# A change to a kernel

A Trainium2 kernel in raw Bass. Each change is traced through the code before it is run; then its result is given, and at the end why.

## The inputs

From the reference program:

~~~python
kernel_name = 'mk_vit_tower_cls_d1_tok_img256_r4_7a7680'
~~~

The reference program's inputs, by name, type and shape:

~~~text
x: float32 [8, 64, 64, 64]
cls_tok: float32 [1, 1, 64]
L0_tok_conv1_w: float32 [16, 64]
L0_tok_conv1_b: float32 [16]
L0_tok_bn_gamma: float32 [16]
L0_tok_bn_beta: float32 [16]
L0_tok_bn_mean: float32 [16]
L0_tok_bn_var: float32 [16]
L0_tok_conv2_w: float32 [9, 16]
L0_tok_conv2_b: float32 [9]
L0_attn_W_Q: float32 [64, 64]
L0_attn_W_K: float32 [64, 64]
L0_attn_W_V: float32 [64, 64]
L0_ffn_attention_mask: float32 [8, 1, 1, 1024]
L0_ffn_wr: float32 [64, 1]
L0_ffn_br: float32 [1]
L0_ffn_w1: float32 [64, 256]
L0_ffn_b1: float32 [256]
L0_ffn_w2: float32 [256, 64]
L0_ffn_b2: float32 [64]
~~~

## The kernel

This version passes the check below. Parts that the changes do not touch are left out, as marked.

~~~python
from contextlib import ExitStack
import concourse.bass as bass
import numpy as np
from concourse import mybir
B, C, H, W = 8, 64, 64, 64
NPAIR = B // 2
CR = C // 4
TAPS = 9
SEQ = C * H + 1
D = W
CH = C * H // 128
HID = 4 * D
GAMMA = 0.96875
SCALE_BASE = 512.0
EPS = 1e-5
TOPK = max(1, int(0.5 * SEQ)) - 1
HS, WS = 5, 16
# ... lines 18 to 21 left out
ROWS_PER_CONV = 512 // W
NCONV = H // ROWS_PER_CONV
NSLOT = CH // 2
NFILL = CH // 4
NQ = CH // 2
NH = HID // 128
LQ, CQ = 4, CH // 4
LR, CP = 8, CH // 8
COLS = CH + 1
VRING, QRING, PRING = 4, 3, 8
# ... lines 32 to 38 stand in the diff
        CONST[name] = (at, at + n)
        at += n
    return at
NCONST = _layout()
def small_constants():
    c = np.zeros((128, NCONST), np.float32)
    def put(name, rows, a):
        s, e = CONST[name]
# ... lines 47 to 55 stand in the diff
        for rw in range(3):
            r0 = 64 * u + rw * YROW
            ym[r0:r0 + YROW] = (np.arange(W) % WS % 3 == rw)
    put("ymask", 128, ym)
    tm = np.zeros((PR * PC, HS, WS))
    sel = np.zeros((27, 3, PR * PC))
# ... lines 62 to 69 left out
    put("tmask", PR * PC, tm)
    put("sel", 27, sel)
    bl = np.zeros((27, 128))
# ... lines 73 to 75 left out
    put("blocks", 27, bl)
    put("rep", TAPS, np.tile(np.eye(TAPS), 3))
    sp = np.zeros((CR, 128))
    one = np.zeros((128, 1))
    for u in range(2):
        for rw in range(3):
            for k in range(CR):
                sp[k, 64 * u + rw * YROW + k] = 1
            one[64 * u + rw * YROW + CR] = 1
    put("spread", CR, sp)
    put("onerow", 128, one)
    v = np.ones((128, 2, COLS))
    v[1:, :, 0] = 0
    put("valid", 128, v)
    put("digits", 128, np.tile(np.arange(1.0, 8.0), (128, 1)))
    return c
def position_tables():
    f = np.float32
    inv_freq = (f(1.0) / np.power(f(10000.0), np.arange(0, D, 2, dtype=f) / f(D))).astype(f)
    pos = (1 + np.arange(CH * 128)).astype(f)
    ang = (pos[:, None] * inv_freq[None, :]).astype(f).astype(np.float64)
    base = ((np.arange(0, D, 2, dtype=f) + f(0.4 * D)) / f(1.4 * D)).astype(np.float64)
    scale = base[None, :] ** (pos[:, None].astype(np.float64) / SCALE_BASE)
    step = (np.arange(CH * 128) % 256 + 1.0)[:, None]
    q = scale * GAMMA ** (step + 256 * (step <= 128))
# ... lines 101 to 108 stand in the diff
    bf16 = mybir.dt.bfloat16
    fp32, i32, u32 = mybir.dt.float32, mybir.dt.int32, mybir.dt.uint32
    ALU, ACT, AX = mybir.AluOpType, mybir.ActivationFunctionType, mybir.AxisListType
    with ExitStack() as ctx:
        def sb(name, shape, dt=fp32):
            return ctx.enter_context(nc.sbuf_tensor(name, shape, dt))
        def sem(name):
            return ctx.enter_context(nc.semaphore(name))
        h_dram = nc.dram_tensor("h_scratch", [B, C * H * W], fp32, kind="Internal").ap()
        cst = sb("cst", [128, NCONST])
        def const(name, rows=128):
            s, e = CONST[name]
            return cst[0:rows, s:e]
        trig = sb("trig", [128, 2, CH, 64])
        wqkv = sb("wqkv", [128, 3, D])
        wproj = sb("wproj", [128, 2, 3, 32])
        wrt = sb("wrt", [D, 1])
        wr_b = sb("wr_b", [128, D])
        w1t = sb("w1t", [128, HID])
        w2t = sb("w2t", [128, NH, D])
        b1t = sb("b1t", [128, NH])
        b2t = sb("b2t", [128, D])
        b2_split = sb("b2_split", [128, D], bf16)
# ... lines 132 to 136 left out
        c2bd = sb("c2bd", [27, 128])
        bnp = sb("bnp", [128, 5])
        bns = sb("bns", [128, 4])
        bn3 = sb("bn3", [128, 2, 3])
# ... lines 141 to 147 stand in the diff
        y3 = sb("y3", [128, H, W])
        patch = sb("patch", [128, 2, WB, 128])
        taps = sb("taps", [128, 2, 2, HS, W])
        strip = sb("strip", [128, 4, HS, W])
        X = sb("X", [128, 2, CH, D])
        xn = sb("xn", [128, CH, 2, D])
        base = sb("base", [128, 2, CH, D])
        yraw = sb("yraw", [128, 2, CH, D])
        xT = sb("xT", [128, CH, 128])
        sq = sb("sq", [128, CH, D])
        st = sb("st", [128, LQ, 5, 2 * CQ])
        def quarter(a, q):
            return a[:, CQ * q:CQ * q + CQ, :, :].rearrange("p c u d -> p u c d") if a is xn \
                else a[:, :, CQ * q:CQ * q + CQ, :]
        def piece(a, r):
            return a[:, :, CP * r:CP * r + CP, :]
        def squares(kind, q):
            if kind:
                return quarter(yraw, q)
            return sq[:, 2 * CQ * (q % 2):2 * CQ * (q % 2) + 2 * CQ, :].rearrange("p (u c) d -> p u c d", u=2)
        def stat(q, n):
            return st[:, q, n, :].rearrange("p (u c) -> p u c", u=2)
        def each_feature(a):
            return a.unsqueeze(3).broadcast_to([128, 2, CQ, D])
        terms = sb("terms", [128, 4, 512])
        t1, t2 = (terms[:, :, :].rearrange("p (r t) n -> p r t n", t=2)[:, :, n, :] for n in range(2))
        qk = sb("qk", [128, 2, 512])
        def reached(k):
# ... lines 176 to 182 stand in the diff
        cl = sb("cl", [1, 832])
        crow, cxn, ctmp, cqkv, ck, ch2, cxn2, cy, cbase, czz = (cl[:, a:b] for a, b in (
            (0, 64), (64, 128), (128, 192), (192, 384), (384, 448), (448, 512), (512, 576), (576, 640),
            (640, 704), (704, 832)))
# ... lines 187 to 189 left out
        wt = sb("wt", [128, 2, COLS])
        wraw = sb("wraw", [128, 2, CH])
        key = sb("key", [128, 2, 2, COLS], i32)
        hi = sb("hi", [128, 2, COLS])
        lo = sb("lo", [128, 2, COLS])
        cmp = sb("cmp", [128, 2, COLS])
        tie = sb("tie", [128, 2, COLS], bf16)
        part = sb("part", [128, 14], bf16)
        need = sb("need", [128, 2])
        wsel = sb("wsel", [128, 2, COLS])
        rank = sb("rank", [128, 2, COLS])
        cmp2 = rank
        pa = ctx.enter_context(nc.psum_tensor("pa", [128, 2, 512], fp32))
        banks = ctx.enter_context(nc.psum_tensor("banks", [128, 6, 512], fp32))
        ps, pv, pt = banks[:, 0:5, :], banks[:, 4, :], banks[:, 5, :]
        retained = ps[:, 2:5:2, 0:128].rearrange("p u (c d) -> p u c d", c=2)
# ... lines 206 to 209 left out
        s_load, s_cload, s_tab = sem("weights_loaded"), sem("conv_weights_loaded"), sem("tables_loaded")
        s_x, s_out = sem("image_loaded"), sem("stored")
        s_x_first = sem("first_half_image_loaded")
        s_xl = [sem(f"tokens_loaded{q}") for q in range(LQ)]
        s_strip = [sem(f"strip_stored{n}") for n in range(4)]
        s_setup, s_gen_w, s_bn3 = sem("setup_step"), sem("tap_weights_ready"), sem("bn_by_column_class_ready")
        s_pad, s_blk = sem("image_padding_zero"), sem("image_cut")
        s_memz, s_zero = sem("weights_zeroed"), sem("tiles_zeroed")
        s_conv = sem("conv1_done")
        s_y3 = sem("y3_ready")
        s_pt, s_patch = sem("patch_transposed"), sem("patch_ready")
        s_gen, s_taps = sem("taps_made"), sem("taps_masked")
        s_app, s_strd = sem("involution_done"), sem("strip_ready")
        s_sum, s_mean, s_cent, s_sq, s_ss, s_var, s_rstd, s_norm = (sem("ln_" + n) for n in (
            "sum", "mean", "centred", "squared", "square_sum", "variance", "rstd", "normed"))
        s_base = sem("base_ready")
        s_xt, s_xte = sem("tokens_transposed"), sem("xT_ready")
        s_qkv, s_rot, s_qk, s_v = sem("qkv_done"), sem("rotated"), sem("qk_ready"), sem("v_ready")
        s_tr, s_qkt, s_u, s_state = sem("qk_transposed"), sem("qkt_ready"), sem("kv_done"), sem("state_ready")
        s_sc, s_ret, s_o, s_h2 = sem("scores_done"), sem("ret_ready"), sem("retention_done"), sem("h2_ready")
        s_prod, s_w = sem("router_products"), sem("router_sums")
        s_cmp, s_cnt, s_chain = sem("count_asked"), sem("count_done"), sem("router_step")
        s_hid, s_gelu, s_y, s_yev = sem("hidden_done"), sem("gelu_done"), sem("ffn_done"), sem("ffn_read")
        s_split = sem("bias_split_step")
        s_mul, s_fin, s_cls = sem("ffn_weighted"), sem("result_ready"), sem("cls_result_ready")
        counting = [s_x, *s_xl, s_out, *s_strip, s_blk, s_conv, s_y3, s_pt, s_patch, s_gen, s_taps, s_app,
                    s_strd, s_sum, s_mean, s_cent, s_sq, s_ss, s_var, s_rstd, s_norm, s_base, s_xt, s_xte, s_qkv,
                    s_rot, s_qk, s_v, s_tr, s_qkt, s_u, s_state, s_sc, s_ret, s_o, s_h2, s_prod, s_w, s_cmp, s_cnt,
                    s_chain, s_hid, s_gelu, s_y, s_yev, s_mul, s_fin, s_cls]
        def at(j, per_pair, n):
            return 1 + max(pair(j) * per_pair + n, 0)
        def is_last(j):
            return pair(j) == NPAIR - 1
        def router_bank(j, n):
            return pa[:, 0, :] if n < NEARLY and not is_last(j) else pt
        def projected(j, t):
            return slot_view(ps[:, 0:2, :] if t == 0 and pair(j) > 0 else pa[:, :, :])
# ... lines 247 to 250 left out
            k = asked_at_once(n)
            return router_bank(j, n)[:, 28:28 + 2 * k].rearrange("p (u k) -> p u k", k=k)
        def choices(j, n):
            at0 = 48 + 16 * (n % 2)
# ... lines 255 to 260 stand in the diff
            return choices(j, n)[:, :, 0:1].rearrange("p u k -> p (u k)")
        def pair(j):
            return j[0] + j[1]
        def rows(g):
# ... lines 265 to 278 left out
        AHEAD = 7
        CONV_AHEAD = 5
        FIRST_AHEAD = 2
        STEP_FILLS = {2 * n - 3: n for n in range(2, NFILL)}
# ... lines 283 to 289 stand in the diff
            for i in range(NPAIR - 1):
                retention((i, 0))
                involution((i, 1))
                ffn((i, 0), True)
            retention((NPAIR - 1, 0))
            ffn((NPAIR - 1, 0), False)
        @block.sync
        def _(sp):
            loads = [0]
            def load(dst, src):
                loads[0] += 1
                sp.dma_start(dst, src).then_inc(s_load, 16)
            def load_image(j, halves=(0, 1)):
                sp.wait_ge(s_ss, at((j[0], j[1] - 1), NORMS, LQ))
                for n in halves:
                    dst = yraw[:, 0, :, :] if n == 1 and pair(j) == 0 else sq
                    if dst is sq:
                        sp.wait_ge(s_blk, at(j, 2, n))
                    src = x[bass.ds(pair(j) * 2, 2), :, H // 2 * n:H // 2 * (n + 1), :]
                    signal = s_x_first if n == 0 and pair(j) == 0 else s_x
                    sp.dma_start(dst[:, :, :], src.rearrange("b c h w -> (b c) h w")).then_inc(signal, 16)
                    if signal is s_x_first:
                        for i, a in enumerate((conv1_b, bn_mean, bn_gamma, bn_beta)):
                            sp.dma_start(bn5[:, i:i + 1], a.rearrange("(p a) -> p a", a=1)).then_inc(s_cload, 16)
            def store_strips(j):
                for g in range(NG):
                    nh = rows(g)
                    sp.wait_ge(s_strd, at(j, NG, g + 1))
                    dst = h_dram[bass.ds(pair(j) * 2, 2), :].rearrange("b (c n) -> (b c) n", c=C)
                    sp.dma_start(dst[:, g * HS * W:(g * HS + nh) * W],
                                 strip[:, g % 4, 0:nh, :].rearrange("p h w -> p (h w)")).then_inc(s_strip[g % 4], 16)
            def load_tokens(j):
                for n in range(4):
                    per = 16 * len(range(n, NG, 4))
# ... lines 324 to 340 stand in the diff
                for n, a in enumerate((W_Q, W_K, W_V)):
                    load(wqkv[hs, n, :], a)
                load(w1t[hs, :], w1)
            load(w2t[:, :, :], w2.rearrange("(h p) d -> p h d", p=128))
# ... lines 345 to 352 left out
            for n in range(2):
                sp.dma_start(trig[:, n, :, :], tables[n, :, :, :]).then_inc(s_tab, 16)
            def first():
                store_strips((0, 0))
                load_tokens((0, 0))
            def ffn(j, more):
                if more:
                    load_tokens((j[0], j[1] + 1))
                    if not is_last((j[0], j[1] + 1)):
                        load_image((j[0], j[1] + 2), halves=(0,))
                store_result(j)
            def retention(j):
                if not is_last(j):
                    load_image((j[0], j[1] + 1), halves=(1,) if pair(j) else (0, 1))
            walk(first, retention, store_strips, ffn)
            sp.wait_ge(s_out, at((0, NPAIR), NSTORED, 0))
        @block.gpsimd
        def _(pool):
            def centre(j, kind, q):
                m = LQ * kind + q
                pool.wait_ge(s_mean, at(j, NORMS, m + 1))
                pool.wait_ge(s_xt, at(j, 2 * NFILL, NFILL * (kind - 1) + NFILL // LQ * (q + 1)))
                nc.gpsimd.tensor_tensor(quarter(xn, q), quarter(X, q), each_feature(stat(q, 1)),
                                        ALU.subtract).then_inc(s_cent, 1)
            def root(j, kind, q):
                pool.wait_ge(s_var, at(j, NORMS, LQ * kind + q + 1))
                nc.gpsimd.tensor_tensor(st[:, q, 4, :], st[:, q, 3, :], half[:, 0:2 * CQ], ALU.pow).then_inc(s_rstd, 1)
            def normalise(j, kind, q):
                pool.wait_ge(s_rstd, at(j, NORMS, LQ * kind + q + 1))
                nc.gpsimd.tensor_tensor(quarter(xn, q), quarter(xn, q), each_feature(stat(q, 4)),
                                        ALU.mult).then_inc(s_norm, 1)
            def router_product(j, q):
                pool.wait_ge(s_cent, at(j, NORMS, LQ + q + 1))
                pool.wait_ge(s_fin, at(j, LR, 0))
                nc.gpsimd.tensor_tensor(quarter(base, q), quarter(xn, q),
                                        wr_b[:, :].unsqueeze(1).unsqueeze(1).broadcast_to([128, 2, CQ, D]),
                                        ALU.mult).then_inc(s_prod, 1)
            def base_quarter(j, q):
                pool.wait_ge(s_norm, at(j, NORMS, LQ + q + 1))
                pool.wait_ge(s_w, at(j, LQ, LQ))
                nc.gpsimd.tensor_tensor(quarter(base, q), quarter(X, q), quarter(xn, q), ALU.add).then_inc(s_base, 1)
            def keys_made(j):
                pool.wait_ge(s_chain, at(j, NCHAIN, NKEYS))
            def add_terms(j, t):
                pool.wait_ge(s_rot, at(j, NSLOT, t + 1))
                pool.wait_ge(s_u, at(j, NSLOT, t - 1))
# ... lines 399 to 401 left out
                nc.gpsimd.tensor_tensor(o[:, :, 1, :, :], a[:, :, 1, :, :], b[:, :, 0, :, :], ALU.add).then_inc(s_qk, 1)
# ... lines 403 to 413 left out
            def first():
# ... lines 415 to 472 left out
        def _(act):
            def cut_image(j, n, b):
# ... lines 475 to 483 left out
                src = yraw[:, 0, :, :] if n == 1 and pair(j) == 0 else sq
# ... lines 485 to 488 left out
            def relus(j, ns=range(NCONV)):
                for n in ns:
                    act.wait_ge(s_conv, at(j, NCONV, n + 1))
                    r0 = n * ROWS_PER_CONV
                    src = pa[:, n % 2, :].rearrange("p (g w) -> p g w", w=WS)
                    dst = y3[:, r0:r0 + ROWS_PER_CONV, :].rearrange("p h (b w) -> p (h b) w", w=WS)
# ... lines 495 to 498 left out
            def involution(j, norm2=True):
                ahead = CONV_AHEAD if norm2 else FIRST_AHEAD
                relus(j, range(ahead))
                for g in range(NG + 1):
                    if norm2 and g == 1:
                        square((j[0], j[1] - 1), 1, 3)
                    if g < NG:
                        K = (rows(g) + 2) * PC
# ... lines 507 to 514 left out
                    if g >= 1:
# ... lines 516 to 525 left out
                        nc.scalar.activation(strip[:, q % 4, 0:nh, :].rearrange("p h w -> p (h w)"),
                                             ps[:, 2 + q % 2, 0:nh * W], ACT.Copy).then_inc(s_strd, 1)
            def square(j, kind, q):
                m = LQ * kind + q
                act.wait_ge(s_cent, at(j, NORMS, m + 1))
                if kind:
                    act.wait_ge(s_out, at(j, NSTORED, 0))
# ... lines 533 to 536 left out
            def read_v(j, t):
                act.wait_ge(s_rot, at(j, NSLOT, t + 1))
                act.wait_ge(s_o, at(j, NSLOT, t - VRING + 1))
                nc.scalar.activation(V[:, t % VRING, :, :].rearrange("p c (g n) -> p g c n", g=4),
                                     projected(j, t)[:, :, 2, :, :], ACT.Copy).then_inc(s_v, 1)
# ... lines 542 to 549 left out
            def retention(j):
                for k in range(NSLOT + 1):
# ... lines 552 to 558 left out
                    if k >= 1:
                        t = k - 1
                        act.wait_ge(s_tr, at(j, NSLOT, t + 1))
                        act.wait_ge(s_o, at(j, NSLOT, t - QRING + 1))
                        nc.scalar.activation(QKT[:, t % QRING, :, :, :].rearrange("p c a l -> p (c a l)"),
                                             pt[:, :], ACT.Copy).then_inc(s_qkt, 1)
# ... lines 565 to 569 left out
            def ffn(j, more):
                for k in range(NQ + 1):
# ... lines 572 to 575 left out
                    if k < NQ:
                        for h in range(NH):
                            act.wait_ge(s_hid, at(j, NQ, k + 1))
                            act.wait_ge(s_y, at(j, NQ, k - 1))
                            nc.scalar.activation(hid[:, k % 2, h, :, :],
                                                 ps[:, 2 * (k % 2):2 * (k % 2) + 2, 256 * h:256 * h + 256],
# ... lines 582 to 586 left out
                    if k >= 1:
                        q = k - 1
                        act.wait_ge(s_y, at(j, NQ, q + 1))
                        act.wait_ge(s_out, at(j, NSTORED, 0))
                        act.wait_ge(s_ss, at(j, NORMS, NORMS))
                        nc.scalar.activation(yraw[:, :, 2 * q:2 * q + 2, :],
                                             pa[:, q % 2, 0:256].rearrange("p (c u d) -> p u c d", c=2, u=2),
                                             ACT.Copy).then_inc(s_yev, 1)
                if more:
                    read_v((j[0], j[1] + 1), 0)
# ... lines 597 to 602 stand in the diff
            act.dma_start(c2t[:, 0:CR], conv2_w).then_inc(s_cload, 16)
            act.dma_start(c2t[:, CR:YROW], conv2_b.rearrange("(p a) -> p a", a=1)).then_inc(s_cload, 16)
            act.wait_ge(s_pad, 4)
            for b in range(WB):
                cut_image((0, 0), 0, b)
            def first():
# ... lines 609 to 614 left out
                for n in range(2):
                    read_fill((0, 0), 0, n, ps[:, n % 4, :])
                square((0, 0), 0, 2)
                read_v((0, 0), 0)
                square((0, 0), 0, 3)
            walk(first, retention, involution, ffn)
        @block.vector
        def _(dve):
# ... lines 623 to 629 stand in the diff
                nc.vector.tensor_reduce(stat(q, 0), quarter(X, q), AX.X, ALU.add).then_inc(s_sum, 1)
                dve.wait_ge(s_sum, at(j, NORMS, m + 1))
                nc.vector.tensor_scalar(st[:, q, 1, :], st[:, q, 0, :], 1.0 / D, None, ALU.mult).then_inc(s_mean, 1)
            def ln_half_sum(j, q, h):
                m = LQ + q
                dve.wait_ge(s_h2, at(j, NSLOT, NSLOT // LQ * q + 2 * (h + 1)))
                dve.wait_ge(s_norm, at(j, NORMS, m + 1 - LQ))
                cs = slice(CQ // 2 * h, CQ // 2 * (h + 1))
                part_sum = nc.vector.tensor_reduce(stat(q, 0)[:, :, cs], quarter(X, q)[:, :, cs, :], AX.X, ALU.add)
                if h:
                    part_sum.then_inc(s_sum, 1)
                    dve.wait_ge(s_sum, at(j, NORMS, m + 1))
                    nc.vector.tensor_scalar(st[:, q, 1, :], st[:, q, 0, :], 1.0 / D, None, ALU.mult).then_inc(s_mean, 1)
            def ln_var(j, kind, q):
                m = LQ * kind + q
                dve.wait_ge(s_sq, at(j, NORMS, m + 1))
                nc.vector.tensor_reduce(stat(q, 2), squares(kind, q), AX.X, ALU.add).then_inc(s_ss, 1)
                dve.wait_ge(s_ss, at(j, NORMS, m + 1))
                nc.vector.tensor_scalar(st[:, q, 3, :], st[:, q, 2, :], 1.0 / D, EPS, ALU.mult, ALU.add).then_inc(s_var, 1)
            def centre(j, kind, q):
                m = LQ * kind + q
                dve.wait_ge(s_mean, at(j, NORMS, m + 1))
                dve.wait_ge(s_cent, at(j, NORMS, m))
                dve.wait_ge(s_xt, at(j, 2 * NFILL, NFILL * (kind - 1) + NFILL // LQ * (q + 1)))
                if kind == 0:
                    dve.wait_ge(s_base, at(j, LQ, 0))
                nc.vector.tensor_tensor(quarter(xn, q), quarter(X, q), each_feature(stat(q, 1)),
# ... lines 657 to 663 left out
            def mask_taps(j, g, u):
                nh = rows(g)
                K = (nh + 2) * PC
# ... lines 667 to 669 left out
                nc.vector.tensor_tensor(
                    taps[0:K, g % 2, u, 0:nh, :].rearrange("p h (b w) -> p h b w", w=WS),
                    ps[0:K, u, 0:nh * W].rearrange("p (h b w) -> p h b w", b=WB, w=WS),
                    const("tmask", K).rearrange("p (h w) -> p h w", w=WS)[:, 0:nh, :].unsqueeze(2).broadcast_to(shape),
# ... lines 674 to 694 left out
            dve.wait_ge(s_zero, 1)
            dve.wait_ge(s_cload, N_CONV_LOADS)
            dve.wait_ge(s_memz, 2)
            nc.vector.tensor_copy(c2rep[:, :].rearrange("p (u n) -> p u n", u=2)[:, :, 0:3 * YROW]
# ... lines 699 to 705 stand in the diff
            nc.vector.tensor_copy(bnp[:, :], pa[:, 0, 0:5])
            nc.vector.tensor_scalar(bns[:, 0:1], pa[:, 0, 4:5], EPS, None, ALU.add)
            for u in range(2):
                hs = slice(64 * u, 64 * u + 64)
                last = nc.vector.tensor_copy(w1_conv[hs, 64 * u:64 * u + 64], pa[hs, 1, 64 * u:64 * u + 64])
            last.then_inc(s_setup, 1)
            chain = [(bns[:, 2:3], bnp[:, 2:3], bns[:, 1:2], ALU.mult),
# ... lines 713 to 715 left out
                     (bns[:, 3:4], bns[:, 0:1], const("onerow"), ALU.add)]
# ... lines 717 to 720 left out
            nc.vector.tensor_tensor(bn3[:, :, :], const("ymask")[:, 0:3].unsqueeze(1).broadcast_to([128, 2, 3]),
                                    bns[:, 2:4].unsqueeze(2).broadcast_to([128, 2, 3]),
# ... lines 723 to 730 left out
            def split_bias():
# ... lines 732 to 735 left out
                src = b2t[:, :]
                for n in range(3):
                    row = const("ident")[:, n:n + 1]
                    dve.wait_ge(s_split, 3 * n)
                    nc.vector.tensor_copy(part_b, src).then_inc(s_split, 1)
# ... lines 741 to 745 left out
                    nc.vector.tensor_tensor(rest, src, part_b, ALU.subtract).then_inc(s_split, 1)
                    src = rest
                dve.wait_ge(s_split, 9)
                nc.vector.tensor_copy(b2_split[:, :], acc).then_inc(s_split, 1)
            def cls_norm(n, src, dst):
                after(n)
                nc.vector.tensor_reduce(cst1[:, 0:1], src, AX.X, ALU.add).then_inc(s_setup, 1)
                after(n + 1)
                nc.vector.tensor_scalar(cst1[:, 1:2], cst1[:, 0:1], 1.0 / D, None, ALU.mult).then_inc(s_setup, 1)
                after(n + 2)
                nc.vector.tensor_scalar(dst, src, cst1[:, 1:2], None, ALU.subtract).then_inc(s_setup, 1)
# ... lines 757 to 760 left out
                nc.vector.tensor_scalar(cst1[:, 2:3], cst1[:, 0:1], 1.0 / D, EPS, ALU.mult, ALU.add).then_inc(s_setup, 1)
                after(n + 6)
                nc.vector.tensor_scalar(dst, dst, cst1[:, 3:4], None, ALU.mult).then_inc(s_setup, 1)
            def class_token(step):
# ... lines 765 to 785 left out
                if step == 5:
# ... lines 787 to 790 left out
                    nc.vector.tensor_copy(wt[0:1, :, 0:1].rearrange("p u c -> p (u c)"),
                                          w_cls[:, :].broadcast_to([1, 2])).then_inc(s_setup, 1)
                    after(39)
            def first_state(j):
                dve.wait_ge(s_o, at(j, NSLOT, 0))
                nc.vector.tensor_copy(P[:, PRING - 1, :], P0[:, :]).then_inc(s_state, 1)
            def rotate(j, t):
                ring = t % 2
                dve.wait_ge(s_qkv, at(j, NSLOT, t + 1))
                dve.wait_ge(s_qk, at(j, NSLOT, t - 1))
                dve.wait_ge(s_y, at((j[0], j[1] - 1), NQ, NQ - 1 + t % 2))
                shape = [128, 2, 4, 128]
                src = projected(j, t)[:, :, 0:2, :, :].rearrange("p g a c n -> p g (a c n)")
                nc.vector.tensor_tensor(terms[:, 2 * ring:2 * ring + 2, :].rearrange("p t (g n) -> p t g n", g=4),
                                        src.unsqueeze(1).broadcast_to(shape),
                                        trig[:, :, 2 * t:2 * t + 2, :].rearrange("p t c n -> p t (c n)")
                                        .unsqueeze(2).broadcast_to(shape), ALU.mult).then_inc(s_rot, 1)
            def first():
# ... lines 809 to 823 left out
            def states(j, t):
                dve.wait_ge(s_u, at(j, NSLOT, t + 1))
                dve.wait_ge(s_o, at(j, NSLOT, t - 2))
                now = 2 * t % PRING
                dve.wait_ge(s_state, at(j, CH + 1, 2 * t + 1))
                nc.vector.scalar_tensor_tensor(P[:, now, :], P[:, (2 * t - 1) % PRING, :], GAMMA ** 256.0,
                                               ps[:, 3, 0:64], ALU.mult, ALU.add).then_inc(s_state, 1)
                dve.wait_ge(s_state, at(j, CH + 1, 2 * t + 2))
                nc.vector.tensor_tensor(P[:, now + 1, :], P[:, now, :], ps[:, 3, 64:128], ALU.add).then_inc(s_state, 1)
# ... lines 833 to 842 stand in the diff
                xs = X[:, :, 2 * t:2 * t + 2, :]
                nc.vector.tensor_tensor(xs, retained, xs,
                                        ALU.add).then_inc(s_h2, 1)
            def retention(j):
                for k in range(NSLOT + 3):
# ... lines 848 to 855 left out
                    if k >= 4 and k % 2 == 0 and (k < NSLOT or is_last(j)):
                        ln_half_sum(j, (k - 4) // 4, (k - 4) // 2 % 2)
                    if k >= 9 and k % 4 == 1 and (k < NSLOT or is_last(j)):
                        ln_var(j, 1, k // 4 - 2)
                    if is_last(j) and k == NSLOT + 1:
                        router_sum(j, 0)
                    if pair(j) == 0 and k == 2:
                        ln_var(j, 0, 3)
                    if pair(j) == 0 and k in (3, 6):
                        normalise(j, 0, 1 + k // 3)
                    if pair(j) > 0 and 1 <= k <= LR - AHEAD:
                        result((j[0], j[1] - 1), AHEAD + k - 1)
                if is_last(j):
# ... lines 869 to 874 left out
            def result(j, r):
                dve.wait_ge(s_yev, at(j, NQ, NQ // LR * (r + 1)))
# ... lines 877 to 879 left out
                dve.wait_ge(s_mul, at(j, LR, r + 1))
                dve.wait_ge(s_base, at(j, LQ, r * LQ // LR + 1))
                nc.vector.tensor_tensor(piece(yraw, r), piece(yraw, r), piece(base, r),
                                        ALU.add).then_inc(s_fin, 1)
            def router_sum(j, q):
                dve.wait_ge(s_prod, at(j, LQ, (q if is_last(j) else PRODUCTS.index(q)) + 1))
                nc.vector.tensor_reduce(wraw[:, :, CQ * q:CQ * q + CQ], quarter(base, q),
                                        AX.X, ALU.add).then_inc(s_w, 1)
# ... lines 888 to 892 left out
            def router_keys(j):
                chained[0] = 0
                dve.wait_ge(s_w, at(j, LQ, LQ))
# ... lines 896 to 922 left out
            def ask_digit(j, n, vals):
# ... lines 924 to 927 left out
                with nc.allow_low_precision("counts up to COLS are exact in bfloat16"):
                    nc.vector.tensor_reduce(part[:, 0:2 * k].rearrange("p (u k) -> p u k", k=k), reached(k),
                                            AX.X, ALU.add).then_inc(s_cmp, 1)
            def take_digit(j, n):
                dve.wait_ge(s_cnt, at(j, NREQ, n + 1))
# ... lines 933 to 936 left out
            def router_step(j, n):
# ... lines 938 to 946 left out
                elif n == 2 * NDIG:
                    link(j, nc.vector.tensor_tensor(cmp[:, :, :], lo[:, :, :], bc(j, n), ALU.is_gt))
                    with nc.allow_low_precision("counts up to COLS are exact in bfloat16"):
                        nc.vector.tensor_reduce(part[:, 0:2], cmp[:, :, :],
                                                AX.X, ALU.add).then_inc(s_cmp, 1)
                else:
                    dve.wait_ge(s_cnt, at(j, NREQ, n))
                    above = counts(j, n - 1)[:, :, 0:1].rearrange("p u k -> p (u k)")
                    link(j, nc.vector.tensor_scalar(need[:, :], above, -1.0, float(TOPK), ALU.mult, ALU.add))
                    nc.vector.tensor_tensor(tie[:, :, :], lo[:, :, :], bc(j, 2 * NDIG), ALU.is_equal).then_inc(s_cmp, 1)
            def router_select(j):
                dve.wait_ge(s_cnt, at(j, NREQ, NREQ))
                inside, totals = pt[:, 96:96 + 2 * COLS], pt[:, 192:192 + 2 * COLS]
                for u in range(2):
                    link(j, nc.vector.tensor_tensor_scan(rank[:, u, :], const("ones")[:, 0:COLS],
                                                         totals[:, u * COLS:(u + 1) * COLS], 0.0, ALU.mult, ALU.add))
# ... lines 963 to 969 left out
                dve.wait_ge(s_out, at(j, NSTORED, 0))
# ... lines 971 to 974 left out
                nc.vector.tensor_tensor(cz, cz, cbase.unsqueeze(1).broadcast_to([1, 2, D]), ALU.add).then_inc(s_cls, 1)
# ... lines 976 to 995 left out
            def ffn(j, more):
# ... lines 997 to 1020 left out
                for r in range(AHEAD if more else LR):
# ... lines 1022 to 1026 left out
            walk(first, retention, involution_and_router, ffn)
        @block.tensor
        def _(pe):
            mm = nc.tensor.matmul
            def conv(j, n):
                pe.wait_ge(s_y3, at(j, NCONV, n - 1))
                pe.wait_ge(s_rot, at(j, NSLOT, 0))
                pe.wait_ge(s_v, at(j, NSLOT, 0))
                pe.wait_ge(s_blk, at(j, 2, 1 + 2 * n // NCONV))
                r0 = 1 + n * ROWS_PER_CONV
                mm(pa[:, n % 2, :].rearrange("p (h b w) -> p b h w", b=WB, w=WS), w1_conv[:, :],
                   xblk[:, :, r0:r0 + ROWS_PER_CONV, 1:WS + 1], start=True, stop=True).then_inc(s_conv, 1)
            def count(j, n):
                pe.wait_ge(s_cmp, at(j, NREQ, n + 1))
                ties = tie[:, :, :].rearrange("p u c -> p (u c)")
                for hs in (slice(0, 64), slice(64, 128)):
# ... lines 1043 to 1049 stand in the diff
                pe.wait_ge(s_norm, at(j, NORMS, LQ * kind + n // (NFILL // LQ) + 1))
                pe.wait_ge(s_xte, at(j, 2 * NFILL, NFILL * kind + n - min(n, ahead)))
                for c in range(4):
                    last = nc.tensor.transpose(bank[:, 128 * c:128 * c + 128],
                                               xn[:, 4 * n + c, :, :].rearrange("p u d -> p (u d)"), const("ident"))
                last.then_inc(s_xt, 1)
            def class_token(step):
                if step == 0:
# ... lines 1058 to 1060 left out
                    nc.tensor.transpose(pa[0:64, 0, 0:1], cxn, const("ident", 1)[:, 0:1]).then_inc(s_setup, 1)
                if step == 1:
                    pe.wait_ge(s_setup, 20)
                    mm(pa[0:1, 0, 0:192], ccol[0:64, 0:1], wqkv[0:64, :, :].rearrange("p a d -> p (a d)"),
                       start=True, stop=True).then_inc(s_setup, 1)
                if step == 2:
                    pe.wait_ge(s_setup, 23)
                    for u in range(2):
                        last = mm(pa[64 * u:64 * u + 64, 1, 0:64], ck, cqkv[:, 128:192], start=True, stop=True)
                    last.then_inc(s_setup, 1)
                if step == 3:
                    pe.wait_ge(s_setup, 32)
                    nc.tensor.transpose(pa[0:64, 0, 0:1], cxn2, const("ident", 1)[:, 0:1]).then_inc(s_setup, 1)
                if step == 4:
# ... lines 1075 to 1078 left out
                    mm(pa[0:1, 1, 64:65], ccol[0:64, 1:2], wrt[:, :], start=True, stop=True).then_inc(s_setup, 1)
# ... lines 1080 to 1085 left out
            def involution(j):
# ... lines 1087 to 1093 left out
                pe.wait_ge(s_h2, at(j, NSLOT, 0))
                pe.wait_ge(s_qkt, at(j, NSLOT, 0))
                pe.wait_ge(s_v, at(j, NSLOT, 0))
                pe.wait_ge(s_state, at(j, CH + 1, 0))
                for k in range(NG + 1):
                    if k < NG:
                        g, nh = k, rows(k)
                        K = (nh + 2) * PC
                        pe.wait_ge(s_patch, at(j, NG, g))
                        for b in range(WB):
                            for u in range(2):
                                us = slice(64 * u, 64 * u + 64)
# ... lines 1106 to 1111 left out
                        for rh in range(3):
                            for u in range(2):
                                us = slice(64 * u, 64 * u + 64)
                                dst = ps[0:K, u, 0:nh * W].rearrange("p (h w) -> p h w", w=W)
# ... lines 1116 to 1125 left out
                    if k >= 1:
                        g, nh = k - 1, rows(k - 1)
                        K = (nh + 2) * PC
# ... lines 1129 to 1131 left out
                        for b in range(WB):
                            for u in range(2):
                                dst = ps[64 * u:64 * u + 64, 2 + g % 2, 0:nh * W].rearrange("p (h w) -> p h w", w=W)
                                last = mm(dst[:, :, WS * b:WS * b + WS], patch[0:K, g % 2, b, 64 * u:64 * u + 64],
# ... lines 1136 to 1139 left out
            def project(j, t, fills=NFILL):
                pe.wait_ge(s_xte, at(j, 2 * NFILL, fills))
                if t == 0 and pair(j) > 0:
# ... lines 1143 to 1145 left out
                if t > 1 or pair(j) == 0:
                    pe.wait_ge(s_rot, at(j, NSLOT, t))
                    pe.wait_ge(s_v, at(j, NSLOT, t))
                for c in range(2):
                    for u in range(2):
                        us = slice(64 * u, 64 * u + 64)
                        last = mm(projected(j, t)[:, 2 * u:2 * u + 2, :, c, :], xT[us, 2 * t + c, :],
                                  wproj[us, :, :, :], start=True, stop=True)
                last.then_inc(s_qkv, 1)
# ... lines 1155 to 1165 stand in the diff
                pe.wait_ge(s_qkt, at(j, NSLOT, t))
                src = qk[:, t % 2, :].rearrange("p (a c n) -> p a c n", c=2, a=2)
                for c in range(2):
                    for a in range(2):
                        last = nc.tensor.transpose(pt[:, 128 * (2 * c + a):128 * (2 * c + a) + 128],
                                                   src[:, a, c, :], const("ident"))
                last.then_inc(s_tr, 1)
            def keys_values(j, t):
                pe.wait_ge(s_v, at(j, NSLOT, t + 1))
                pe.wait_ge(s_state, at(j, CH + 1, 2 * t + 1))
                if pair(j) == 0 and t + 1 in STEP_FILLS:
                    pe.wait_ge(s_xte, at(j, 2 * NFILL, STEP_FILLS[t + 1] + 1))
                src = qk[:, t % 2, :].rearrange("p (a c n) -> p a c n", c=2, a=2)
                for c in range(2):
                    for u in range(2):
                        us = slice(64 * u, 64 * u + 64)
                        last = mm(ps[us, 3, 64 * c:64 * c + 64], src[:, 1, c, us], V[:, t % VRING, c, us],
                                  start=True, stop=True)
                last.then_inc(s_u, 1)
            def from_state(j, t):
                pe.wait_ge(s_state, at(j, CH + 1, 2 * t + 2))
                pe.wait_ge(s_h2, at(j, NSLOT, t))
                for c in range(2):
                    for hs in (slice(0, 64), slice(64, 128)):
                        for u in range(2):
                            us = slice(64 * u, 64 * u + 64)
                            mm(retained[hs, u, c, :], QKT[us, t % QRING, c, 0, hs],
# ... lines 1193 to 1203 stand in the diff
                pe.wait_ge(s_cls, at(j, 1, 0))
                pe.wait_ge(s_strd, at(j, NG, NG))
                pe.wait_ge(s_taps, at(j, 2 * NG, 2 * NG))
                pe.wait_ge(s_patch, at(j, NG, NG))
                pe.wait_ge(s_y3, at(j, NCONV, NCONV))
                if pair(j) > 0:
                    pe.wait_ge(s_xte, at(j, 2 * NFILL, NFILL))
                for k in range(NSLOT + 3):
                    if 1 <= k < NSLOT:
                        project(j, k, fills=k // 2 + 1)
                    if pair(j) == 0 and k in STEP_FILLS:
                        pe.wait_ge(s_state, at(j, CH + 1, 2 * k - 1))
                        pe.wait_ge(s_h2, at(j, NSLOT, k - 3))
                        fill(j, 0, STEP_FILLS[k], ps[:, 3, :])
# ... lines 1218 to 1254 left out
            def ffn(j, more):
                pe.wait_ge(s_split, 10)
                pe.wait_ge(s_h2, at(j, NSLOT, NSLOT))
                pe.wait_ge(s_state, at(j, CH + 1, CH + 1))
                pe.wait_ge(s_qkt, at(j, NSLOT, NSLOT))
# ... lines 1260 to 1265 left out
                for k in range(NQ + 1):
                    if k < NQ:
# ... lines 1268 to 1271 left out
                        for h in range(NH):
                            for u in range(2):
                                us = slice(64 * u, 64 * u + 64)
# ... lines 1275 to 1286 left out
                    if k == 1 and more:
                        pe.wait_ge(s_cmp, at(j, NREQ, NEARLY + 1))
# ... lines 1289 to 1314 left out
            mm(pa[0:27, 0, 0:128], const("rep", TAPS), c2rep[:, :], start=True, stop=True).then_inc(s_setup, 1)
# ... lines 1316 to 1326 left out
            def first():
# ... lines 1328 to 1339 left out
def kernel(**inputs):
# ... lines 1341 to 1348 left out
    for name, a in feeds:
        arrays[f"in_{name}_dram"] = a
        args.append(nc.dram_tensor(f"in_{name}_dram", a.shape, _mybir.dt.from_np(a.dtype), kind="ExternalInput").ap())
    args.append(nc.dram_tensor("out_0_dram", (B, SEQ, D), _mybir.dt.float32, kind="ExternalOutput").ap())
# ... lines 1353 to 1355 left out
~~~

## The check

Each version is built for the chip and then run in the instruction-level simulator with its race detector on. The run must end, and the outputs must be finite and agree with the reference within bounds. A version can fail by a data race, a semaphore race, a deadlock, NaN or inf, wrong values, a read of memory that it has not written, or a refusal by the build. The simulator fills memory that was never written with NaN and refuses most reads of bytes that still belong to an earlier tile.

## Change 1, to the kernel above

~~~diff
--- before.py
+++ after.py
@@ -32,7 +32,7 @@
 CONST = {}
 def _layout():
     at = 0
-    for name, n in (("ident", 128), ("cmask", 256), ("tri", 128), ("ones", 128), ("ymask", 64),
+    for name, n in (("ident", 128), ("cmask", 192), ("tri", 256), ("ones", 128), ("ymask", 64),
                     ("tmask", HS * WS), ("sel", 3 * PR * PC), ("blocks", 128),
                     ("rep", 27), ("spread", 128), ("valid", 2 * COLS), ("digits", 7),
                     ("onerow", 1)):
@@ -47,9 +47,11 @@
         c[:rows, s:e] = a.reshape(rows, e - s)
     i = np.arange(128)
     put("ident", 128, np.eye(128))
-    causal = (i[:, None] <= i[None, :]) * 1.0
-    put("cmask", 128, np.stack([causal * GAMMA ** -256.0, causal], axis=1))
-    put("tri", 128, (i[:, None] < i[None, :]) * 1.0)
+    causal = (i[:64, None] <= i[None, :64]) * 1.0
+    full, first = np.ones((64, 64)), GAMMA ** -256.0
+    put("cmask", 128, np.block([[causal, causal * first, full * first], [full, causal, causal * first]]))
+    before = (i[:, None] < i[None, :]) * 1.0
+    put("tri", 128, np.stack([before, np.roll(before, (64, 64), (0, 1))], axis=1))
     put("ones", 128, np.ones((128, 128)))
     ym = np.zeros((128, W))
     for u in range(2):
@@ -101,8 +103,9 @@
     k = 1.0 / scale * GAMMA ** -step
     out = []
     for trig in (np.cos(ang), np.sin(ang)):
-        t = np.stack([trig * q, trig * k], axis=1)
-        out.append(t.reshape(NSLOT, 2, 128, 2, 32).transpose(2, 0, 3, 1, 4).reshape(128, CH, 64))
+        t = np.stack([trig * q, trig * k], axis=1).reshape(NSLOT, 2, 128, 2, 32)
+        t[:, 1] = np.roll(t[:, 1], 64, axis=1)
+        out.append(t.transpose(2, 0, 3, 1, 4).reshape(128, CH, 64))
     return np.ascontiguousarray(np.stack(out), dtype=np.float32)
 def vit_tower(nc, x, cls_tok, conv1_w, conv1_b, bn_gamma, bn_beta, bn_mean, bn_var, conv2_w, conv2_b,
               W_Q, W_K, W_V, wr, br, w1, b1, w2, b2, consts, tables, out):
@@ -141,7 +144,7 @@
         w1_conv = sb("w1_conv", [128, 128])
         gen_w = sb("gen_w", [128, 3, PR * PC])
         ones_b = sb("ones_b", [128, 128], bf16)
-        tri_b = sb("tri_b", [128, 128], bf16)
+        tri_b = sb("tri_b", [128, 2, 128], bf16)
         half = sb("half", [128, 2 * CQ])
         xblk = sb("xblk", [128, WB, H + 2, PC])
         scores = sb("scores", [128, 2, 512])
@@ -176,7 +179,7 @@
             return qk[:, 0, 0:2 * k * COLS].rearrange("p (u k c) -> p u k c", u=2, k=k)
         V = sb("V", [128, VRING, 2, 128])
         QKT = sb("QKT", [128, QRING, 2, 2, 128])
-        RT = scores[:, :, :].rearrange("p r (u c n) -> p r u c n", u=2, c=2)
+        RT = scores[:, :, 0:2 * 192].rearrange("p r (u n) -> p r u n", u=2)
         P = sb("P", [128, PRING, D])
         P0 = sb("P0", [128, D])
         hid = terms[:, :, :].rearrange("p (k h) (u n) -> p k h u n", h=2, u=2)
@@ -255,6 +258,14 @@
             return router_bank(j, n)[:, at0:at0 + 16].rearrange("p (u k) -> p u k", k=8)
         def asked_at_once(n):
             return 2 ** BITS[n % NDIG] - 1 if n < 2 * NDIG else 1
+        def by_halves(tokens, tile, q):
+            chunks = tokens.rearrange("(c l d) -> l c d", l=128, d=D)
+            lower, upper, cs = slice(0, 64), slice(64, 128), CQ * q
+            return ((chunks[:, cs:cs + CQ:2, :], tile[:, cs:cs + CQ:2, :]),
+                    (chunks[upper, cs + 1:cs + CQ:2, :], tile[lower, cs + 1:cs + CQ:2, :]),
+                    (chunks[lower, cs + 1:cs + CQ:2, :], tile[upper, cs + 1:cs + CQ:2, :]))
+        def result_rows(j, u):
+            return out[pair(j) * 2 + u, 1:SEQ, :].rearrange("s d -> (s d)")
         def unit(n):
             return float(2 ** sum(BITS[n % NDIG + 1:]))
         def best(j, n):
@@ -283,7 +294,7 @@
         CLS_STRIPS = (6, 7, 8, 10, 11, 12)
         NCHAIN, NKEYS = 72, 7
         NORMS = 2 * LQ
-        NSTORED = 16 * (2 * LQ + 2)
+        NSTORED = 16 * (6 * LQ + 2)
         block = ctx.enter_context(nc.Block())
         def walk(first, retention, involution, ffn):
             first()
@@ -324,17 +335,15 @@
                     sp.wait_ge(s_strip[n], at(j, per, per))
                 sp.wait_ge(s_base, at(j, LQ, 0))
                 for q in range(LQ):
-                    cs = slice(CQ * q, CQ * q + CQ)
                     for u in range(2):
-                        src = h_dram[bass.ds(pair(j) * 2 + u, 1), :].rearrange("a (c l d) -> l (a c) d", l=128, d=D)
-                        sp.dma_start(X[:, u, cs, :], src[:, cs, :]).then_inc(s_xl[q], 16)
+                        for src, dst in by_halves(h_dram[pair(j) * 2 + u, :], X[:, u, :, :], q):
+                            sp.dma_start(dst, src).then_inc(s_xl[q], 16)
             def store_result(j):
                 for q in range(LQ):
                     sp.wait_ge(s_fin, at(j, LR, LR // LQ * (q + 1)))
-                    cs = slice(CQ * q, CQ * q + CQ)
-                    for u in range(2):
-                        dst = out[bass.ds(pair(j) * 2 + u, 1), 1:SEQ, :].rearrange("a (c l) d -> l (a c) d", l=128)
-                        sp.dma_start(dst[:, cs, :], yraw[:, u, cs, :]).then_inc(s_out, 16)
+                    for u in range(1 if is_last(j) else 2):
+                        for dst, src in by_halves(result_rows(j, u), yraw[:, u, :, :], q):
+                            sp.dma_start(dst, src).then_inc(s_out, 16)
             load_image((0, 0))
             for u in range(2):
                 hs = slice(64 * u, 64 * u + 64)
@@ -597,6 +606,11 @@
                 act.wait_ge(s_cls, at(j, 1, 1))
                 for u in range(2):
                     act.dma_start(out[bass.ds(pair(j) * 2 + u, 1), 0, :], czz[:, D * u:D * u + D]).then_inc(s_out, 16)
+                if is_last(j):
+                    for q in range(LQ):
+                        act.wait_ge(s_fin, at(j, LR, LR // LQ * (q + 1)))
+                        for dst, src in by_halves(result_rows(j, 1), yraw[:, 1, :, :], q):
+                            act.dma_start(dst, src).then_inc(s_out, 16)
             act.dma_start(cst[:, :], consts).then_inc(s_cload, 16)
             act.dma_start(bn5[:, 4:5], bn_var.rearrange("(p a) -> p a", a=1)).then_inc(s_cload, 16)
             act.dma_start(c1w[:, :], conv1_w).then_inc(s_cload, 16)
@@ -623,7 +637,7 @@
             def ln_sum(j, kind, q):
                 m = LQ * kind + q
                 if kind == 0:
-                    dve.wait_ge(s_xl[q], at(j, 32, 32))
+                    dve.wait_ge(s_xl[q], at(j, 96, 96))
                 else:
                     dve.wait_ge(s_h2, at(j, NSLOT, NSLOT // LQ * (q + 1)))
                 dve.wait_ge(s_norm, at(j, NORMS, m + 1 - LQ))
@@ -699,7 +713,7 @@
                                   .rearrange("p u (r k) -> p u r k", k=YROW),
                                   c2t[:, :].unsqueeze(1).unsqueeze(1).broadcast_to([TAPS, 2, 3, YROW]))
             nc.vector.tensor_copy(ones_b[:, :], const("ones"))
-            nc.vector.tensor_copy(tri_b[:, :], const("tri")).then_inc(s_setup, 1)
+            nc.vector.tensor_copy(tri_b[:, :, :].rearrange("p o l -> p (o l)"), const("tri")).then_inc(s_setup, 1)
             after(2)
             nc.vector.tensor_tensor(c2bd[:, :], pa[0:27, 0, 0:128], const("blocks", 27), ALU.mult).then_inc(s_setup, 1)
             after(4)
@@ -833,10 +847,8 @@
             def mask_scores(j, t):
                 dve.wait_ge(s_sc, at(j, NSLOT, t + 1))
                 dve.wait_ge(s_o, at(j, NSLOT, t - 1))
-                nc.vector.tensor_tensor(RT[:, t % 2, :, :, :],
-                                        ps[:, 0:2, 0:256].rearrange("p u (c n) -> p u c n", c=2),
-                                        const("cmask").rearrange("p (c n) -> p c n", c=2).unsqueeze(1)
-                                        .broadcast_to([128, 2, 2, 128]),
+                nc.vector.tensor_tensor(RT[:, t % 2, :, :], ps[:, 0:2, 0:192],
+                                        const("cmask").unsqueeze(1).broadcast_to([128, 2, 192]),
                                         ALU.mult).then_inc(s_ret, 1)
             def add_residual(j, t):
                 dve.wait_ge(s_o, at(j, NSLOT, t + 1))
@@ -1043,7 +1055,10 @@
                     if n < NREQ - 1:
                         last = mm(counts(j, n)[hs], ones_b[:, hs], part[:, 0:2 * asked_at_once(n)], start=True, stop=True)
                     else:
-                        mm(pt[hs, 96:96 + 2 * COLS], tri_b[:, hs], ties, start=True, stop=True)
+                        inside = pt[:, 96:96 + 2 * COLS].rearrange("p (u c) -> p u c", c=COLS)
+                        for o in range(2):
+                            mm(inside[hs, :, 1 - o:COLS:2], tri_b[:, o, hs], tie[:, :, 1 - o:COLS:2],
+                               start=True, stop=True)
                         last = mm(pt[hs, 192:192 + 2 * COLS], ones_b[:, hs], ties, start=True, stop=True)
                 last.then_inc(s_cnt, 1)
             def fill(j, kind, n, bank, ahead=0):
@@ -1155,11 +1170,13 @@
             def score(j, t):
                 pe.wait_ge(s_qkt, at(j, NSLOT, t + 1))
                 pe.wait_ge(s_ret, at(j, NSLOT, t))
-                for c in range(2):
+                for c, keys, queries, at0 in ((0, 0, slice(0, 128), 64), (0, 64, slice(64, 128), 128),
+                                              (1, 64, slice(0, 128), 0), (1, 0, slice(0, 64), 0)):
                     for u in range(2):
                         r = slice(64 * u, 64 * u + 64)
-                        last = mm(ps[:, u, 128 * c:128 * c + 128], QKT[r, t % QRING, c, 1, :],
-                                  QKT[r, t % QRING, c, 0, :], start=True, stop=True)
+                        last = mm(ps[keys:keys + 64, u, at0:at0 + queries.stop - queries.start],
+                                  QKT[r, t % QRING, c, 1, keys:keys + 64], QKT[r, t % QRING, c, 0, queries],
+                                  start=True, stop=True)
                 last.then_inc(s_sc, 1)
             def turn(j, t):
                 pe.wait_ge(s_qk, at(j, NSLOT, t + 1))
@@ -1193,11 +1210,13 @@
                                P[us, (2 * t + c - 1) % PRING, :], start=(c == 0), stop=False)
             def output(j, t):
                 pe.wait_ge(s_ret, at(j, NSLOT, t + 1))
+                lower, upper, both = slice(0, 64), slice(64, 128), slice(0, 128)
                 for c in range(2):
                     for u in range(2):
-                        for hs in (slice(0, 64), slice(64, 128)):
-                            last = mm(retained[hs, u, c, :], RT[:, t % 2, u, c, hs],
-                                      V[:, t % VRING, c, 64 * u:64 * u + 64], start=False, stop=(c == 1))
+                        for hs, ks, at0 in (((lower, lower, 64), (upper, both, 128)),
+                                            ((lower, both, 0), (upper, upper, 64)))[c]:
+                            last = mm(retained[hs, u, c, :], RT[ks, t % 2, u, at0:at0 + 64],
+                                      V[ks, t % VRING, c, 64 * u:64 * u + 64], start=False, stop=(c == 1))
                 last.then_inc(s_o, 1)
             def retention(j):
                 pe.wait_ge(s_gelu, at(j, NH * NQ, 0))
~~~

### Trace

1. Hunks in order.
 - Constants: `cmask` 256→192 columns, `tri` 128→256, each with new contents.
 - Tables: odd chunks of `trig` are rolled by 64 rows.
 - `tri_b` becomes [128,2,128] bf16; `RT` becomes [128,2,2,192] over `scores`.
 - New helpers `by_halves`, `result_rows`; `NSTORED` becomes 16*(6*LQ+2).
 - Sync: `load_tokens` and `store_result` issue three DMAs per (q,u); the last pair's u=1 stores move to the scalar queue, gated by `s_fin`.
 - Vector: `s_xl` threshold 96, wider `tri_b` copy, new `mask_scores` view.
 - PE: `count` splits the `tri_b` product by column parity; `score` packs into 192 columns of `ps` banks 0 and 1; `output` uses half-row operands into banks 2 and 4.

2. Layout intended: CH = 32 and CQ = 8. `by_halves` views 262144 elements as [128,32,64]. For q=0 it takes chunks 0,2,4,6 straight, then chunks 1,3,5,7 with rows 64..127 into tile rows 0..63 and the reverse. For q=3 the last odd chunk is 31, within bounds. The load unpacks `src, dst` and the store unpacks `dst, src`, each calling `dma_start(dst, src)`. Both directions agree, every element is named once, and partitions change only through dim 0. `out[..., 1:SEQ, :]` has 4096*64 contiguous elements, so its flattening is exact.

3. Does each token keep its own rotary angle and decay? `t` has shape [16,2,128,2,32], and `t[:, 1]` is [16,128,2,32]. Rolling axis 1 puts token 64 at row 0 and token 0 at row 64, matching step 2. The transpose and reshape are the previous ones.

4. Semaphore counts for loads: two images times three DMAs times 16 gives 96 per `s_xl[q]` per pair. `dve.wait_ge(s_xl[q], at(j, 96, 96))` asks 97 for pair 0 and 193 for pair 1, the 1 being the base that `at` adds to every counting semaphore. Only the full sum meets it, so no partial DMA can pass.

5. Stores: 4*2*3 = 24 plus the two class rows is 26, so `NSTORED` = 416. In the last pair sync issues 12, scalar 12, class rows 2: again 26. Can a mixed order meet an `s_out` wait early? Increments of pair j come after `s_fin` of j or `s_cls` of j. The first depends on `s_yev`, whose producer waits `act.wait_ge(s_out, at(j, NSTORED, 0))`; the second follows `dve.wait_ge(s_out, at(j, NSTORED, 0))` on the vector queue. Earlier pairs have therefore landed. The final sync wait covers both queues.

6. Could the new `s_fin` waits on scalar deadlock? They stand at the end of `ffn`, after every `s_yev` increment of that pair, with `more` false. `result` needs `s_yev`, `s_mul` and `s_base`; scalar has no later work for this pair. The wait is fed. It also orders the `yraw` read after the vector add.

7. `score`, with six 64x64 blocks as (rows, columns):
 - c=0, keys 0, queries 0..127 fills rows 0..63, columns 64..191.
 - c=0, keys 64, queries 64..127 fills rows 64..127, columns 128..191.
 - c=1, keys 64, queries 0..127 fills rows 64..127, columns 0..127.
 - c=1, keys 0, queries 0..63 fills rows 0..63, columns 0..63.
 All 128x192 is written once, so `mask_scores` reads nothing stale. Each matmul has start and stop, and nothing accumulates in banks 0 and 1. `start` clears bits, not data, by the Trainium skill's PSUM page. Row group u always goes to bank u.

8. Mask against those blocks. Columns 0..63 are odd-chunk positions 0..63, the later tokens: rows 0..63 need causal and rows 64..127 (earlier tokens) need full; `[causal, full]` fits. Columns 64..127: lower rows are even chunk early-on-early, `causal * first`; upper rows are odd chunk early-on-early, plain `causal`. Columns 128..191: lower `full * first`, upper `causal * first`. The factor GAMMA^-256 belongs to even chunks because `q` carries the extra 256 where `step <= 128`. It agrees.

9. `output`. c=0: lower queries use RT[0:64, 64:128] with V[0:64]; upper queries use all rows of 128:192. c=1: positions 0..63 use all rows of 0:64; positions 64..127 use RT[64:128, 64:128] with V[64:128]. The omitted halves are exactly the acausal zero blocks. Operand partitions agree (0 or 64), and outputs start at 0 or 64. Accumulation continues from `from_state`, whose `start=(c == 0)` is untouched.

10. Row tiles in one bank: `from_state` puts rows 64..127 into bank 4, and then `output` c=0, u=1, lower uses rows 0..63 into bank 4. The skill says different row tiles writing one bank and quadrant at once collide. Between them come the `s_ret` wait, c=0 u=0 lower into bank 2, and a full-row matmul for c=0 u=0 upper. The last `from_state` matmul uses rows 64..127 with the upper columns, which that full-row matmul also needs. Matmuls start and complete in program order. The row-half changes within `output` itself always have a full-row matmul into that same bank between them. This does not prove separation in time on every point; the calls between the two functions are in omitted lines. It remains a small risk.

11. `count`: columns 1,3,..,31 (16) belong to even chunks and take `tri_b[:, 0]`; columns 0,2,..,32 (17) take the rolled one. All 33 columns per image are written before `last` increments `s_cnt`. Column 0 is the class token, live only in row 0: the rolled diagonal there is before[64,64] = 0, so its own tie adds nothing. Could invalid rows of column 0 carry ties into row 0? `totals` sums that same column already, so a nonzero there would have upset the later ranks; the key-making lines are omitted.

12. `tri_b` copy: 256 columns on both sides, from `cst` after `s_cload`. `RT` needs 384 of 512 columns of `scores`. `ps[:, 0:2, 0:192]` and the broadcast mask are both [128,2,192], with one PSUM input.

13. Other users of token order: residual, V, xT, norms and the feed-forward part stay row by row, so the permutation passes through and the stores undo it. Space grows by 256 B in `cst` and 256 B in `tri_b`; several allocations are omitted, so no total can be formed.

14. Weighing: counts, masks, tables, ranks and both DMA directions agree. The riskiest new access is the half-row matmul in `output` into bank 4, which the intervening full-row matmul and in-order matmul completion mostly close; the space total is the other unknown. The version should pass.

Verdict before the run: it passes the check (chance of passing: 86 in 100).

### Result

The version failed with a data race.

~~~text
PsumBankConflict: PSUM bank conflict (core 0): PE WRITE(banks) and the earlier PE WRITE(banks) both use PSUM bank 6, partitions 0-31, and nothing orders them: the earlier instruction is PE instruction #381 and engine PE is only synchronized with PE instructions through #367. PSUM collision: two Tensor Engine matmuls from different row tiles (stationary operands at SBUF partitions 64 and 0, tiling mode 64x64) write the same PSUM bank quadrant (partitions 0-63 and 0-63) without ordering. The PE array runs different row tiles of one tiling mode concurrently; on trn2 this is NRT error 1004 (PSUM_COLLISION) at 4 or more fp32 columns per matmul and silently wrong sums at 1-2 columns.
Prior Instruction I-6112 :  PE Matmult out=[dt.float32@banks_set+2112:[[3072, 64], [1, 64]]] in=[dt.float32@P_set+32768:[[512, 64], [1, 64]], dt.float32@QKT_set+98560:[[1536, 64], [1, 64]]] start_tensor_calc=False stop_tensor_calc=False tile_size=(64, 64) tile_position=(64, 0) 
Current Instruction I-6131 :  PE Matmult out=[dt.float32@banks_set+2048:[[3072, 64], [1, 64]]] in=[dt.float32@V_set+64:[[1024, 64], [1, 64]], dt.float32@scores_set+256:[[1024, 64], [1, 64]]] start_tensor_calc=False stop_tensor_calc=False tile_size=(64, 64) tile_position=(0, 0) 
~~~

## Trying a fix

Step 10 found it: I-6112 is `from_state` c=1, u=1, lower, row tile 64; I-6131 is `output` c=0, u=1, lower, row tile 0. PE synchronization through #367 misses #381. By the same slip, u=0, upper, c=1 meets in bank 4. One completion wait covers both.

~~~diff
--- before.py
+++ after.py
@@ -235,4 +235,5 @@
         s_hid, s_gelu, s_y, s_yev = sem("hidden_done"), sem("gelu_done"), sem("ffn_done"), sem("ffn_read")
         s_split = sem("bias_split_step")
+        s_from_state = sem("state_part_done")
         s_mul, s_fin, s_cls = sem("ffn_weighted"), sem("result_ready"), sem("cls_result_ready")
         counting = [s_x, *s_xl, s_out, *s_strip, s_blk, s_conv, s_y3, s_pt, s_patch, s_gen, s_taps, s_app,
@@ -1207,8 +1208,10 @@
                         for u in range(2):
                             us = slice(64 * u, 64 * u + 64)
-                            mm(retained[hs, u, c, :], QKT[us, t % QRING, c, 0, hs],
-                               P[us, (2 * t + c - 1) % PRING, :], start=(c == 0), stop=False)
+                            last = mm(retained[hs, u, c, :], QKT[us, t % QRING, c, 0, hs],
+                                      P[us, (2 * t + c - 1) % PRING, :], start=(c == 0), stop=False)
+                last.then_inc(s_from_state, 1)
             def output(j, t):
                 pe.wait_ge(s_ret, at(j, NSLOT, t + 1))
+                pe.wait_ge(s_from_state, pair(j) * NSLOT + t + 1)
                 lower, upper, both = slice(0, 64), slice(64, 128), slice(0, 128)
                 for c in range(2):
~~~

The last `from_state` matmul now signals completion, and `output` waits for it before its first row-half write, in every slot. The count starts at zero and gains NSLOT per pair, so slot t needs `pair(j) * NSLOT + t + 1`; the signal is always issued earlier on PE. No memory is added. Within `output`, half-row and full-row matmuls on one quadrant differ in tiling mode. A fault hidden later, in the stores or the router, remains the main risk. Chance of passing: 87 in 100.

The patched version passed the check.

The run confirms that the completion wait cures the fault and that nothing later hid behind it; the patched version was not run on a chip. The wait stands before all of `output`, so it also holds the full-row blocks, which did not need it. The second pair in the cause, `u=0`, upper, `c=1`, is not in the message. "bank 4" in the cause is the message's numbering, index 2 of `banks`. "always issued earlier" rests on left-out calls, though `start=(c == 0)` requires it.

## Why change 1 failed

The deciding rule is in the message and in the Trainium skill's PSUM page: different row tiles may not access one bank at once. Before the change every `output` matmul used all 128 rows, so these two functions put no second row tile of the tiling mode that `from_state` uses into either bank. Whether the two matmuls would overlap on a chip, with at least four others between them, is not run.

The trace in hindsight. Step 10 named the exact pair, then called it "a small risk". It assumed that "a full-row matmul for c=0 u=0 upper" and in-order completion separate the two. That matmul writes partitions 64..127 and the pair writes 0..63, but wherever it writes, a full-row matmul is neither a wait nor an explicit drain. The printed slices `(upper, both, 128)` and `(lower, lower, 64)` show this, and no printed matmul of `from_state` or `output` between them is full-row in the lower columns. The step also reasoned from the last `from_state` matmul, in the upper columns, while the earlier write in the message comes two matmuls before it.

In-order start and completion is not exclusion: the skill's tensor-engine page has row tiles running concurrently, about 4 ns apart.

The step also counted the `s_ret` wait as separation. `mask_scores` waits for `s_sc`, raised by `score`, and for `s_o` of an earlier slot, and for nothing that `from_state` raises. The doubt over the omitted calls was fair, since a `score` issued after `from_state` would have let `s_ret` order the pair; with no order shown, the step should have counted the pair as unordered. Step 14 repeats "mostly close". The patched version supplies the missing order with `s_from_state`.

Step 10's remark about changes within `output` is true, but the lower and upper half-row blocks write different quadrants anyway. The numbers in steps 4, 5, 7, 11 and 13 recount correctly.

To carry over. When full-row matmuls are cut to half-row ones, list for each bank and quadrant the row tile and tiling mode of every earlier writer, and require between different row tiles of one tiling mode a wait that follows the earlier write's completion, directly or through another engine's signal, or an explicit drain; a full-row matmul is neither.
